# Graph-attention kernel in raw Bass: set-up of the constant matrices (identity, quadrant blocks) and its split between the Pool and Vector engines

A Trainium2 kernel in raw Bass, reviewed for correctness before it was run.

## The reference

~~~python
import numpy as np
import jax
import jax.numpy as jnp
def _softmax(x, axis=-1):
    return jax.nn.softmax(x, axis=axis)
def _gelu(x):
    return jax.nn.gelu(x, approximate=True)
def _silu(x):
    return jax.nn.silu(x)
def _sigmoid(x):
    return jax.nn.sigmoid(x)
def _layernorm(x, axis=-1, eps=1e-5):
    m = jnp.mean(x, axis=axis, keepdims=True)
    v = jnp.var(x, axis=axis, keepdims=True)
    return (x - m) / jnp.sqrt(v + eps)
def _scatter_add(tgt, idx, src, axis=0):
    return tgt.at[idx].add(src)
def _segment_sum(src, seg, n):
    return jax.ops.segment_sum(src, seg, n)
kernel_name = 'mk_adj_preln_d1_adj_256_747664'
def setup_inputs(seed: int = 0):
    np.random.seed(seed)
    _w = jnp.asarray
    def _rec_inputs():
        import jax
        import jax.numpy as jnp
        _gk = jax.random.key(seed)
        x = -0.0005207 + 1.001 * jax.random.normal(jax.random.fold_in(_gk, 1), (8192, 256), jnp.float32)
        _a = jax.random.bernoulli(jax.random.fold_in(_gk, 2), 0.00195312, (8192, 8192))
        _a = jnp.logical_or(_a, jnp.swapaxes(_a, -1, -2))
        _a = jnp.logical_or(_a, jnp.eye(8192, dtype=bool))
        adj = _a.astype(jnp.int32)
        return x, adj
    x, adj = _rec_inputs()
    def _L0_gnn_setup():
        import jax, jax.numpy as jnp
        import numpy as np
        N, D, H = (8192, 256, 128)
        NEG_BIG = -1000000000.0
        LEAKY_SLOPE = 0.01
        key = jax.random.key(seed)
        ks = jax.random.split(key, 6)
        inlayer = jax.random.normal(ks[0], (N, D), jnp.float32)
        inlayer2 = jax.random.normal(ks[1], (N, D), jnp.float32)
        adj_mat = jax.random.randint(ks[2], (N, N), 0, 2, jnp.int32)
        W = jax.random.uniform(ks[3], (H, D), jnp.float32, -1.0, 1.0) * np.float32(np.sqrt(6.0 / (D + H)))
        b = jnp.zeros((H,), jnp.float32)
        w1 = jax.random.uniform(ks[4], (H,), jnp.float32, -1.0, 1.0) * np.float32(np.sqrt(6.0 / (H + 1)))
        b1 = jnp.zeros((1,), jnp.float32)
        w2 = jax.random.uniform(ks[5], (H,), jnp.float32, -1.0, 1.0) * np.float32(np.sqrt(6.0 / (H + 1)))
        b2 = jnp.zeros((1,), jnp.float32)
        return {'inlayer': inlayer, 'inlayer2': inlayer2, 'adj_mat': adj_mat, 'W': W, 'b': b, 'w1': w1, 'b1': b1, 'w2': w2, 'b2': b2}
    _L0_gnn_all = _L0_gnn_setup()
    _L0_gnn_in = {k: v for k, v in _L0_gnn_all.items() if k in ('inlayer2', 'W', 'b', 'w1', 'b1', 'w2', 'b2', )}
    del _L0_gnn_all
    return {
        "x": x,
        "adj": adj,
        "L0_gnn_inlayer2": _L0_gnn_in["inlayer2"],
        "L0_gnn_W": _L0_gnn_in["W"],
        "L0_gnn_b": _L0_gnn_in["b"],
        "L0_gnn_w1": _L0_gnn_in["w1"],
        "L0_gnn_b1": _L0_gnn_in["b1"],
        "L0_gnn_w2": _L0_gnn_in["w2"],
        "L0_gnn_b2": _L0_gnn_in["b2"],
    }
def reference(x, adj, L0_gnn_inlayer2, L0_gnn_W, L0_gnn_b, L0_gnn_w1, L0_gnn_b1, L0_gnn_w2, L0_gnn_b2):
    import jax
    import jax.numpy as jnp
    def _L0_gnn_ref(inlayer, inlayer2, adj_mat, W, b, w1, b1, w2, b2):
        import jax, jax.numpy as jnp
        import numpy as np
        N, D, H = (8192, 256, 128)
        NEG_BIG = -1000000000.0
        LEAKY_SLOPE = 0.01
        h = inlayer2 @ W.T + b
        f1 = h @ w1 + b1
        f2 = h @ w2 + b2
        logits = f1[:, None] + f2[None, :]
        bias_mat = NEG_BIG * (1.0 - (adj_mat > 0).astype(jnp.float32))
        coefs = jax.nn.softmax(jax.nn.leaky_relu(logits, LEAKY_SLOPE) + bias_mat, axis=-1)
        vals = coefs @ inlayer
        return vals
    h = jnp.maximum(_layernorm(x, axis=-1), 0.0)
    x = x + _L0_gnn_ref(h, L0_gnn_inlayer2, adj, L0_gnn_W, L0_gnn_b, L0_gnn_w1, L0_gnn_b1, L0_gnn_w2, L0_gnn_b2)
    return x
_drawn_inputs = setup_inputs
def setup_inputs(seed=0):
    import zlib
    import numpy as np
    out = dict(_drawn_inputs(seed))
    spreads = {'L0_gnn_b': (0.0, 0.657)}
    factors = {}
    for name, (base, spread) in spreads.items():
        noise = np.random.default_rng([zlib.crc32(name.encode()), seed]).standard_normal(out[name].shape)
        drawn = base * np.exp(spread * noise) if base else spread * noise
        out[name] = jnp.asarray(drawn.astype(out[name].dtype))
    for name, factor in factors.items():
        out[name] = (out[name] * factor).astype(out[name].dtype)
    return out
~~~

## The kernel before

This version failed with a data race:

~~~text
RaceCondition: Serialization hazard (Pool instruction with Q7 core 2 writing SBUF partitions 32-47 then Pool instruction with Q7 core 0 writing SBUF partitions 32-47): the earlier instruction is Pool instruction #9 and engine Pool is only synchronized with Pool instructions through #7 when the current instruction issues; two Q7 cores both reading, or both writing, the same 16 SBUF partitions at the same time can corrupt data and hang the Pool engine (seen on trn2 hardware). Make the Pool engine wait for the earlier instruction's completion before it issues the current one.
Earlier instruction:
I-209 :  PL TensorScalarAffineSelect out=[dt.float32@ident_set:[[128, 128], [1, 128]]] in=[R[Pool_val_1065353216_210], dt.float32@ident_set:[[128, 128], [1, 128]]] base=0 pattern=[[-1, 128]] channel_multiplier=1 compare_op=AluOpType.not_equal fill_value=nan  update:S[ident_ready]++1
Current instruction:
I-213 :  PL Memset out=[dt.float32@quads_set+4128:[[128, 32], [1, 32]]] mode=Const constant=1065353216  update:S[quads_ready]++1
~~~

~~~python
from contextlib import ExitStack
import concourse.bass as bass
from concourse import mybir
ALU = mybir.AluOpType
ACT = mybir.ActivationFunctionType
AX = mybir.AxisListType
F32 = mybir.dt.float32
F16 = mybir.dt.float16
BF16 = mybir.dt.bfloat16
I32 = mybir.dt.int32
P = 128
B = 32
Q = P // B
SLOPE = 0.01
EPS = 1e-5
H_SCALE = 2.0 ** 11
W_SCALE = 2.0 ** 15
def graph_attention(nc, x, adj, inlayer2, W, b, w1, b1, w2, b2, out):
    N, D = x.shape
    HID = W.shape[0]
    ROWS = N // P
    CHUNK = 4096
    NCH = N // CHUNK
    CQ = CHUNK // Q
    MC = CQ // B
    TS = 8
    NS = ROWS // TS
    SC = MC // TS
    SQ = TS * B
    DV = D + 1
    DVP = D + 2
    HD = D // P
    HALF = TS // 2
    RAW = (TS * 2 * DVP - TS * 2 * D) // 2
    assert HID == P and D == 2 * P and NCH == 2 and SC == Q == 4 and NS == 8
    adj_q = adj.rearrange("(i g r) (c q n) -> i c q r g n", g=Q, r=B, q=Q, n=CQ)
    x_rows = x.rearrange("(i p) d -> i p d", p=P)
    out_rows = out.rearrange("(i p) d -> i p d", p=P)
    x_q = x.rearrange("(c q k t s) d -> c k q s t d", c=NCH, q=Q, k=SC, t=TS)
    in2_q = inlayer2.rearrange("(c q k t s) d -> c k q s t d", c=NCH, q=Q, k=SC, t=TS)
    with ExitStack() as ctx:
        def sb(name, shape, dt):
            return ctx.enter_context(nc.sbuf_tensor(name, shape, dt))
        def sem(name):
            return ctx.enter_context(nc.semaphore(name))
        H = sb("H", [P, ROWS, 2, DVP], F16)
        b_all = sb("b_all", [P, NCH * CQ], F32)
        adj_sb = sb("adj_sb", [P, NCH, Q * CQ], I32)
        mask = sb("mask", [P, NCH, Q * CQ], BF16)
        wgt = sb("wgt", [P, NCH, Q, CQ], F32)
        wT = sb("wT", [P, 4, TS, P], F32)
        w_lo = sb("w_lo", [P, 4, TS, P], F16)
        gc = sb("gc", [P, 2, Q * ROWS], F32)
        neg_c = sb("neg_c", [P, Q * ROWS], F32)
        x_res = sb("x_res", [P, 2, D], F32)
        o_sb = sb("o_sb", [P, 2, D], F32)
        h_mean = sb("h_mean", [P, D], F32)
        no_nb = sb("no_nb", [P, 2], F32)
        den = sb("den", [P, 2], F32)
        r_den = sb("r_den", [P, 2], F32)
        h_f32 = sb("h_f32", [P, 2, HALF, D], F32)
        ident = sb("ident", [P, P], F32)
        quads = sb("quads", [P, P], F32)
        pick = sb("pick", [P, Q, P], F32)
        same = sb("same", [P, B], F32)
        W_sb = sb("W_sb", [P, D], F32)
        w12 = sb("w12", [P, 2], F32)
        b_col = sb("b_col", [P, 1], F32)
        b12 = sb("b12", [1, 2], F32)
        ones = sb("ones", [P, P], F32)
        b_rep = sb("b_rep", [P, P], F32)
        U = sb("U", [P, HD, 2], F32)
        cst = sb("cst", [P, 2], F32)
        f_col = sb("f_col", [P, ROWS, 2], F32)
        stats = sb("stats", [P, ROWS, 6], F32)
        mv = sb("mv", [P, ROWS, 2], F32)
        tiny = sb("tiny", [P, 8], F32)
        f2_rel = sb("f2_rel", [P, ROWS], F32)
        t_row = sb("t_row", [P, ROWS], F32)
        low = sb("low", [P, 2, ROWS], F32)
        minus_half = sb("minus_half", [P, TS], F32)
        var_eps = sb("var_eps", [P, ROWS], F32)
        rstd = sb("rstd", [P, ROWS], F32)
        D_big = sb("D_big", [P, ROWS], F32)
        D_inv = sb("D_inv", [P, ROWS], F32)
        D_parts = sb("D_parts", [P, ROWS, 2], F16)
        D_inv_parts = sb("D_inv_parts", [P, ROWS, 2], F16)
        h_mul = sb("h_mul", [P, ROWS], F32)
        h_add = sb("h_add", [P, ROWS], F32)
        h_sum = sb("h_sum", [2, D], F32)
        rp = ctx.enter_context(nc.psum_tensor("rp", [P, 2, CQ], F32))
        acc = ctx.enter_context(nc.psum_tensor("acc", [P, 2, 512], F32))
        small = ctx.enter_context(nc.psum_tensor("small", [P, 2, 512], F32))
        t_ps = small[:, 0, :]
        hm_ps = small[:, 0, 0:D]
        fc_ps = small[:, 1, 0:2 * ROWS]
        cst_ps = small[:, 1, 2 * ROWS:2 * ROWS + 2]
        U_ps = small[:, 1, 2 * ROWS + 2:2 * ROWS + 2 + 2 * HD]
        fm_ps = small[0:1, 1, 256:256 + P]
        F_ps = small[:, 1, 384:385]
        hs_ps = small[0:2, 1, 0:D]
        b_ps = rp[:, :, :].rearrange("p a n -> p (a n)")
        w_hi = wT[:, :, :, :].rearrange("p a t i -> p (a t i)").bitcast(BF16).rearrange(
            "p (a t i e) -> p a t i e", a=4, t=TS, e=2)[:, :, :, :, 1]
        def in2_stage(k):
            slot = wgt[:, k // 2, :, :].rearrange("p g n -> p (g n)") if k < 4 else \
                adj_sb[:, (k - 4) // 2, :].bitcast(F32)
            return slot[:, (k % 2) * TS * D:(k % 2 + 1) * TS * D].rearrange("p (t d) -> p t d", d=D)
        def x_stage(k):
            room = H[:, TS * k:TS * (k + 1), :, :].rearrange("p t a d -> p (t a d)").bitcast(F32)
            return room[:, RAW:RAW + TS * D].rearrange("p (t d) -> p t d", d=D)
        in2T = wT[:, :, :, :].rearrange("p (a h) t i -> p a h (t i)", h=HD)
        f2_blocks = w_lo[:, :, :, :].rearrange("p a t i -> p (a t i)").bitcast(F32).rearrange(
            "p (j s) -> p j s", s=B)
        small_loaded = sem("small_loaded")
        in2_loaded = [sem(f"in2_loaded{i}") for i in range(NS)]
        xs_loaded = [sem(f"xs_loaded{i}") for i in range(NS)]
        zeroed = sem("zeroed")
        ident_ready = sem("ident_ready")
        quads_ready = sem("quads_ready")
        ones_ready = sem("ones_ready")
        b_rep_ready = sem("b_rep_ready")
        pick_ready = sem("pick_ready")
        u_ps_ready = sem("u_ps_ready")
        u_ready = sem("u_ready")
        in2T_ps_ready = sem("in2T_ps_ready")
        in2T_act = sem("in2T_act")
        in2T_dve = sem("in2T_dve")
        f_strip_done = sem("f_strip_done")
        dve_step = sem("dve_step")
        f_max_part = sem("f_max_part")
        fm_ps_ready = sem("fm_ps_ready")
        f_max_ready = sem("f_max_ready")
        F_ps_ready = sem("F_ps_ready")
        f2_rel_ready = sem("f2_rel_ready")
        blocks_ready = sem("blocks_ready")
        b_ps_ready = sem("b_ps_ready")
        b_ready = sem("b_ready")
        low_ready = sem("low_ready")
        t_ps_ready = sem("t_ps_ready")
        gc_exp = sem("gc_exp")
        gc_ready = sem("gc_ready")
        D_exp = sem("D_exp")
        d_parts_ready = sem("d_parts_ready")
        var_ready = sem("var_ready")
        rstd_ready = sem("rstd_ready")
        h_affine_ready = sem("h_affine_ready")
        h_ready = sem("h_ready")
        hi_ready = sem("hi_ready")
        lo_ready = sem("lo_ready")
        h_sum_done = sem("h_sum_done")
        h_sum_ready = sem("h_sum_ready")
        h_mean_ps_ready = sem("h_mean_ps_ready")
        h_mean_ready = sem("h_mean_ready")
        adj_loaded = [sem(f"adj_loaded{c}") for c in range(NCH)]
        m_ready = sem("m_ready")
        r_ready = sem("r_ready")
        p_ready = sem("p_ready")
        t_ready = sem("t_ready")
        lo_split = sem("lo_split")
        mm_done = sem("mm_done")
        x_loaded = [sem(f"x_loaded{i}") for i in range(2)]
        fin_step = sem("fin_step")
        o_ready = sem("o_ready")
        o_stored = [sem(f"o_stored{i}") for i in range(2)]
        def row_tiles(eng, body):
            body(0, 0, 0)
            with eng.Fori(0, ROWS // 2 - 1) as v:
                body(2 * v + 1, 1, v)
                body(2 * v + 2, 0, v + 1)
            body(ROWS - 1, 1, ROWS // 2 - 1)
        def is_row(I, n):
            return type(I) is int and I == n
        block = ctx.enter_context(nc.Block())
        def load_strip(eng, stage, source, k, signal, quadrants):
            for q in quadrants:
                eng.dma_start(stage[B * q:B * (q + 1), :, :], source[k // SC, k % SC, q]).then_inc(signal, 16)
        def load_adj(eng, I, c, quadrants):
            for q in quadrants:
                eng.dma_start(adj_sb[B * q:B * (q + 1), c, :].rearrange("p (g n) -> p g n", g=Q),
                              adj_q[I, c, q]).then_inc(adj_loaded[c], 16)
        def first_loads(eng, quadrants):
            for k in range(NS):
                load_strip(eng, in2_stage(k), in2_q, k, in2_loaded[k], quadrants)
            for k in range(2):
                load_strip(eng, x_stage(k), x_q, k, xs_loaded[k], quadrants)
        def second_loads(eng, quadrants):
            eng.wait_ge(in2T_ps_ready, HD * 6)
            load_adj(eng, 0, 0, quadrants)
            for k in range(2, 5):
                load_strip(eng, x_stage(k), x_q, k, xs_loaded[k], quadrants)
        def third_loads(eng, quadrants):
            eng.wait_ge(in2T_ps_ready, HD * 8)
            load_adj(eng, 0, 1, quadrants)
            for k in range(5, NS):
                load_strip(eng, x_stage(k), x_q, k, xs_loaded[k], quadrants)
        @block.sync
        def _(sp):
            sp.dma_start(W_sb[:, :], W).then_inc(small_loaded, 16)
            sp.dma_start(w12[:, 0:1], w1.rearrange("(h o) -> h o", o=1)).then_inc(small_loaded, 16)
            sp.dma_start(w12[:, 1:2], w2.rearrange("(h o) -> h o", o=1)).then_inc(small_loaded, 16)
            sp.dma_start(b_col[:, :], b.rearrange("(h o) -> h o", o=1)).then_inc(small_loaded, 16)
            sp.dma_start(b12[:, 0:1], b1.rearrange("(h o) -> h o", o=1)).then_inc(small_loaded, 16)
            sp.dma_start(b12[:, 1:2], b2.rearrange("(h o) -> h o", o=1)).then_inc(small_loaded, 16)
            first_loads(sp, (0, 1))
            second_loads(sp, (0, 1))
            third_loads(sp, (0, 1))
            sp.dma_start(x_res[:, 0, :], x_rows[0]).then_inc(x_loaded[0], 16)
            def body(I, par, half):
                if not is_row(I, ROWS - 1):
                    for c in range(NCH):
                        sp.wait_ge(m_ready, 2 * I + (c + 1))
                        load_adj(sp, I + 1, c, (0, 1))
                if not is_row(I, 0):
                    sp.wait_ge(o_ready, I)
                    sp.dma_start(out_rows[I - 1], o_sb[:, 1 - par, :]).then_inc(o_stored[1 - par], 16)
                if not is_row(I, ROWS - 1):
                    sp.dma_start(x_res[:, 1 - par, :], x_rows[I + 1]).then_inc(x_loaded[1 - par], 16)
            row_tiles(sp, body)
            sp.wait_ge(o_ready, ROWS)
            sp.dma_start(out_rows[ROWS - 1], o_sb[:, 1, :]).then_inc(o_stored[1], 16)
            for i in range(2):
                sp.wait_ge(o_stored[i], 16 * ROWS // 2)
        @block.gpsimd
        def _(pool):
            nc.gpsimd.memset(ident[:, :], 0.0).then_inc(zeroed, 1)
            nc.gpsimd.memset(quads[:, :], 0.0).then_inc(zeroed, 1)
            nc.gpsimd.memset(minus_half[:, :], -0.5).then_inc(zeroed, 1)
            pool.wait_ge(zeroed, 3)
            nc.gpsimd.affine_select(out=ident[:, :], in_=ident[:, :], compare_op=ALU.not_equal, fill=1.0, base=0,
                                    pattern=[[-1, P]], channel_multiplier=1).then_inc(ident_ready, 1)
            for q in range(Q):
                nc.gpsimd.memset(quads[B * q:B * (q + 1), B * q:B * (q + 1)], 1.0).then_inc(quads_ready, 1)
            def rstds(k):
                pool.wait_ge(var_ready, k + 1)
                nc.gpsimd.tensor_tensor(rstd[:, TS * k:TS * (k + 1)], var_eps[:, TS * k:TS * (k + 1)],
                                        minus_half[:, :], ALU.pow).then_inc(rstd_ready, 1)
            def low_of_values(n):
                pool.wait_ge(h_ready, HALF * (n + 1))
                pool.wait_ge(hi_ready, n + 1)
                nc.gpsimd.tensor_tensor(H[:, HALF * n:HALF * (n + 1), 1, 0:D], h_f32[:, n % 2, :, :],
                                        H[:, HALF * n:HALF * (n + 1), 0, 0:D], ALU.subtract).then_inc(lo_ready, 1)
            def low_of_weights(I, k):
                pool.wait_ge(t_ready, 8 * I + (k + 1))
                nc.gpsimd.tensor_tensor(w_lo[:, k % 4, :, :], wT[:, k % 4, :, :], w_hi[:, k % 4, :, :],
                                        ALU.subtract).then_inc(lo_split, 1)
            for k in range(NS):
                rstds(k)
                low_of_values(2 * k)
                low_of_values(2 * k + 1)
                if k >= 1:
                    low_of_weights(0, k - 1)
            low_of_weights(0, NS - 1)
            with pool.Fori(1, ROWS) as I:
                for k in range(NS):
                    low_of_weights(I, k)
        @block.scalar
        def _(act):
            first_loads(act, (2, 3))
            for k in range(NS):
                act.wait_ge(in2T_ps_ready, HD * k + 1)
                if k >= 2:
                    act.wait_ge(f_strip_done, k - 1)
                nc.scalar.copy(in2T[:, k % 2, 0, :], rp[:, 0, :]).then_inc(in2T_act, 1)
                if k == 6:
                    second_loads(act, (2, 3))
            third_loads(act, (2, 3))
            act.wait_ge(f2_rel_ready, 1)
            nc.scalar.activation(D_big[:, :], f2_rel[:, :], ACT.Exp, scale=SLOPE).then_inc(D_exp, 1)
            nc.scalar.activation(D_inv[:, :], f2_rel[:, :], ACT.Exp, scale=-SLOPE).then_inc(D_exp, 1)
            act.wait_ge(t_ps_ready, 1)
            for kind in range(2):
                nc.scalar.activation(gc[:, kind, :].rearrange("p (c q m) -> p q c m", c=NCH, q=Q),
                                     t_ps.rearrange("p (q e c m) -> p q e c m", q=Q, e=2, c=NCH)[:, :, kind, :, :],
                                     ACT.Exp).then_inc(gc_exp, 1)
            act.wait_ge(b_ps_ready, 1)
            nc.scalar.activation(b_all[:, :], b_ps, ACT.Exp, scale=1.0 - SLOPE).then_inc(b_ready, 1)
            def relu_part(I, g, c):
                nc.scalar.activation(rp[:, g % 2, :], b_all[:, c * CQ:(c + 1) * CQ], ACT.Relu,
                                     scale=gc[:, 0, bass.ds(Q * I + g, 1)],
                                     bias=neg_c[:, bass.ds(Q * I + g, 1)]).then_inc(r_ready, 1)
            def mask_part(I, c):
                act.wait_ge(adj_loaded[c], 64 * I + 64)
                nc.scalar.activation(mask[:, c, :], adj_sb[:, c, :], ACT.Relu, scale=W_SCALE).then_inc(m_ready, 1)
            def values(k):
                act.wait_ge(h_affine_ready, k + 1)
                for j in range(TS * k, TS * (k + 1)):
                    n = j // HALF
                    if j % HALF == 0 and n >= 2:
                        act.wait_ge(hi_ready, n - 1)
                        act.wait_ge(lo_ready, n - 1)
                    nc.scalar.activation(h_f32[:, n % 2, j % HALF, :], x_stage(k)[:, j % TS, :], ACT.Relu,
                                         scale=h_mul[:, j:j + 1], bias=h_add[:, j:j + 1]).then_inc(h_ready, 1)
            mask_part(0, 0)
            act.wait_ge(gc_ready, 1)
            act.wait_ge(b_ready, 1)
            relu_part(0, 0, 0)
            relu_part(0, 1, 0)
            for n in range(2, 5):
                if n == 2:
                    values(0)
                act.wait_ge(p_ready, n - 1)
                relu_part(0, n % Q, n // Q)
            act.wait_ge(m_ready, 1)
            load_adj(act, 1, 0, (2, 3))
            mask_part(0, 1)
            act.wait_ge(m_ready, 2)
            load_adj(act, 1, 1, (2, 3))
            def body(I):
                for u in range(NS):
                    c, g = divmod(u, Q)
                    if is_row(I, 0) and u + 1 < NS:
                        values(u + 1)
                    n = u + 5
                    if n < 2 * Q:
                        act.wait_ge(p_ready, 8 * I + (n - 1))
                        act.nop(nofuse=True)
                        relu_part(I, n % Q, n // Q)
                    elif not is_row(I, ROWS - 1):
                        act.wait_ge(p_ready, 8 * I + (n - 1))
                        act.nop(nofuse=True)
                        relu_part(I + 1, n % Q, n // Q - NCH)
                    if g == 1 and not is_row(I, ROWS - 1):
                        mask_part(I + 1, c)
                    if g == 3 and not (is_row(I, ROWS - 1) or is_row(I, ROWS - 2)):
                        act.wait_ge(m_ready, 2 * I + (c + 3))
                        load_adj(act, I + 2, c, (2, 3))
            body(0)
            with act.Fori(1, ROWS - 2) as I:
                body(I)
            body(ROWS - 2)
            body(ROWS - 1)
        @block.vector
        def _(dve):
            steps = [0]
            def then_wait(ins):
                steps[0] += 1
                ins.then_inc(dve_step, 1)
                dve.wait_ge(dve_step, steps[0])
            nc.vector.memset(ones[:, :], 1.0).then_inc(ones_ready, 1)
            dve.wait_ge(ones_ready, 1)
            dve.wait_ge(small_loaded, 6 * 16)
            nc.vector.tensor_scalar(b_rep[:, :], ones[:, :], b_col[:, 0:1], None, ALU.mult).then_inc(b_rep_ready, 1)
            dve.wait_ge(ident_ready, 1)
            for q in range(Q):
                nc.vector.tensor_copy(pick[:, q, :].rearrange("p (a r) -> p a r", a=Q),
                                      ident[:, B * q:B * (q + 1)].unsqueeze(1).broadcast_to([P, Q, B])
                                      ).then_inc(pick_ready, 1)
            nc.vector.tensor_reduce(same[:, :], ident[:, :].rearrange("p (q s) -> p s q", q=Q), AX.X,
                                    ALU.add).then_inc(pick_ready, 1)
            dve.wait_ge(u_ps_ready, 1)
            nc.vector.tensor_copy(cst[:, :], cst_ps).then_inc(u_ready, 1)
            nc.vector.tensor_copy(U[:, :, :].rearrange("p h o -> p (h o)"), U_ps).then_inc(u_ready, 1)
            for k in range(NS):
                dve.wait_ge(in2T_ps_ready, HD * k + 2)
                if k >= 2:
                    dve.wait_ge(f_strip_done, k - 1)
                nc.vector.tensor_copy(in2T[:, k % 2, 1, :], rp[:, 1, :]).then_inc(in2T_dve, 1)
            def strip_stats(k):
                dve.wait_ge(xs_loaded[k], 64)
                for j in range(TS * k, TS * (k + 1)):
                    ins = nc.vector.bn_stats(out=stats[:, j, :], in_=x_stage(k)[:, j % TS, :])
                then_wait(ins)
                for j in range(TS * k, TS * (k + 1)):
                    ins = nc.vector.bn_aggr(out=mv[:, j, :], in_=stats[:, j, :])
                then_wait(ins)
                nc.vector.tensor_scalar(var_eps[:, TS * k:TS * (k + 1)], mv[:, TS * k:TS * (k + 1), 1], EPS, None,
                                        ALU.add).then_inc(var_ready, 1)
            dve.wait_ge(u_ready, 2)
            dve.wait_ge(f_strip_done, NS)
            then_wait(nc.vector.tensor_copy(f_col[:, :, :].rearrange("p j o -> p (j o)"), fc_ps))
            nc.vector.reduce_max(tiny[:, 0:1], f_col[:, :, 1], AX.X).then_inc(f_max_part, 1)
            dve.wait_ge(fm_ps_ready, 1)
            nc.vector.reduce_max(tiny[0:1, 1:2], fm_ps, AX.X).then_inc(f_max_ready, 1)
            then_wait(nc.vector.tensor_tensor(tiny[:, 4:5], cst[:, 0:1], cst[:, 1:2], ALU.add))
            dve.wait_ge(F_ps_ready, 1)
            then_wait(nc.vector.tensor_copy(tiny[:, 2:3], F_ps))
            nc.vector.tensor_scalar(f2_rel[:, :], f_col[:, :, 1], tiny[:, 2:3], None,
                                    ALU.subtract).then_inc(f2_rel_ready, 1)
            then_wait(nc.vector.tensor_tensor(tiny[:, 5:6], tiny[:, 4:5], tiny[:, 2:3], ALU.add))
            then_wait(nc.vector.tensor_scalar(t_row[:, :], f_col[:, :, 0], tiny[:, 5:6], 1.0 - SLOPE, ALU.add, ALU.mult))
            nc.vector.tensor_scalar(low[:, 0, :], t_row[:, :], 0.0, None, ALU.min).then_inc(low_ready, 1)
            nc.vector.tensor_scalar(low[:, 1, :], t_row[:, :], -1.0, 0.0, ALU.mult, ALU.min).then_inc(low_ready, 1)
            dve.wait_ge(f2_rel_ready, 1)
            dve.wait_ge(pick_ready, Q + 1)
            nc.vector.tensor_tensor(f2_blocks, f2_rel[:, :].unsqueeze(2).broadcast_to([P, ROWS, B]),
                                    same[:, :].unsqueeze(1).broadcast_to([P, ROWS, B]),
                                    ALU.mult).then_inc(blocks_ready, 1)
            dve.wait_ge(gc_exp, 2)
            then_wait(nc.vector.tensor_scalar(gc[:, :, :], gc[:, :, :], W_SCALE, None, ALU.mult))
            nc.vector.tensor_scalar(neg_c[:, :], gc[:, 1, :], -1.0, None, ALU.mult).then_inc(gc_ready, 1)
            dve.wait_ge(D_exp, 2)
            then_wait(nc.vector.tensor_scalar(D_big[:, :], D_big[:, :], H_SCALE, None, ALU.mult))
            nc.vector.tensor_copy(D_parts[:, :, 0], D_big[:, :])
            then_wait(nc.vector.tensor_copy(D_inv_parts[:, :, 0], D_inv[:, :]))
            nc.vector.tensor_tensor(D_parts[:, :, 1], D_big[:, :], D_parts[:, :, 0], ALU.subtract)
            then_wait(nc.vector.tensor_tensor(D_inv_parts[:, :, 1], D_inv[:, :], D_inv_parts[:, :, 0], ALU.subtract))
            def affine(k):
                at = slice(TS * k, TS * (k + 1))
                dve.wait_ge(rstd_ready, k + 1)
                then_wait(nc.vector.tensor_tensor(h_mul[:, at], rstd[:, at], D_big[:, at], ALU.mult))
                nc.vector.scalar_tensor_tensor(out=h_add[:, at], in0=mv[:, at, 0], scalar=-1.0, in1=h_mul[:, at],
                                               op0=ALU.mult, op1=ALU.mult).then_inc(h_affine_ready, 1)
            def high_of_values(n):
                at = slice(HALF * n, HALF * (n + 1))
                dve.wait_ge(h_ready, HALF * (n + 1))
                nc.vector.tensor_copy(H[:, at, :, D], D_parts[:, at, :])
                nc.vector.tensor_copy(H[:, at, 0, 0:D], h_f32[:, n % 2, :, :]).then_inc(hi_ready, 1)
            def weights(I, g, c):
                dve.wait_ge(r_ready, 8 * I + (Q * c + g + 1))
                dve.wait_ge(m_ready, 2 * I + (c + 1))
                nc.vector.scalar_tensor_tensor(out=wgt[:, c, g, :], in0=rp[:, g % 2, :],
                                               scalar=gc[:, 1, bass.ds(Q * I + g, 1)],
                                               in1=mask[:, c, g * CQ:(g + 1) * CQ], op0=ALU.add,
                                               op1=ALU.min).then_inc(p_ready, 1)
            def turn(I, k):
                c, s = divmod(k, SC)
                dve.wait_ge(p_ready, 8 * I + Q * (c + 1))
                if not (is_row(I, 0) and k < 4):
                    dve.wait_ge(mm_done, 8 * I + (k - 3) if k >= 3 else 8 * I - (3 - k))
                nc.vector.transpose(wT[:, k % 4, :, :].rearrange("p t (g r) -> p g t r", g=Q),
                                    wgt[:, c, :, s * SQ:(s + 1) * SQ]).then_inc(t_ready, 1)
            def finish(I, par, half):
                dve.wait_ge(mm_done, 8 * I + 8)
                nc.vector.tensor_scalar(no_nb[:, par:par + 1], acc[:, par, D:DV], 0.0, None,
                                        ALU.is_equal).then_inc(fin_step, 1)
                dve.wait_ge(fin_step, 4 * I + 1)
                nc.vector.tensor_tensor(den[:, par:par + 1], acc[:, par, D:DV], no_nb[:, par:par + 1],
                                        ALU.add).then_inc(fin_step, 1)
                dve.wait_ge(fin_step, 4 * I + 2)
                nc.vector.reciprocal(r_den[:, par:par + 1], den[:, par:par + 1]).then_inc(fin_step, 1)
                dve.wait_ge(fin_step, 4 * I + 3)
                dve.wait_ge(x_loaded[par], 16 * half + 16)
                nc.vector.scalar_tensor_tensor(out=x_res[:, par, :], in0=acc[:, par, 0:D], scalar=r_den[:, par:par + 1],
                                               in1=x_res[:, par, :], op0=ALU.mult, op1=ALU.add).then_inc(fin_step, 1)
                dve.wait_ge(fin_step, 4 * I + 4)
                dve.wait_ge(o_stored[par], 16 * half)
                nc.vector.scalar_tensor_tensor(out=o_sb[:, par, :], in0=h_mean[:, :], scalar=no_nb[:, par:par + 1],
                                               in1=x_res[:, par, :], op0=ALU.mult, op1=ALU.add).then_inc(o_ready, 1)
            strip_stats(0)
            affine(0)
            weights(0, 0, 0)
            weights(0, 1, 0)
            high_of_values(0)
            high_of_values(1)
            weights(0, 2, 0)
            weights(0, 3, 0)
            strip_stats(1)
            affine(1)
            def body(I, par, half):
                for u in range(NS):
                    c, g = divmod(u, Q)
                    if c == 0:
                        weights(I, g, 1)
                    elif not is_row(I, ROWS - 1):
                        weights(I + 1, g, 0)
                    turn(I, u)
                    if is_row(I, 0):
                        if u + 2 < NS:
                            strip_stats(u + 2)
                            affine(u + 2)
                        if u + 1 < NS:
                            high_of_values(2 * u + 2)
                            high_of_values(2 * u + 3)
                    if u == 3 and not is_row(I, 0):
                        finish(I - 1, 1 - par, half - 1 + par)
                if is_row(I, 0):
                    dve.wait_ge(h_sum_done, 1)
                    nc.vector.tensor_scalar(h_sum[:, :], hs_ps, 1.0 / (H_SCALE * N), None,
                                            ALU.mult).then_inc(h_sum_ready, 1)
                    dve.wait_ge(h_mean_ps_ready, 1)
                    then_wait(nc.vector.tensor_copy(h_mean[:, :], hm_ps))
            row_tiles(dve, body)
            finish(ROWS - 1, 1, ROWS // 2 - 1)
        @block.tensor
        def _(pe):
            pe.wait_ge(small_loaded, 6 * 16)
            pe.wait_ge(b_rep_ready, 1)
            pe.matmul(cst_ps, b_rep[:, :], w12[:, :], start=True, stop=False)
            pe.matmul(cst_ps, ones[0:1, :], b12[:, :], start=False, stop=True)
            for h in range(HD):
                mm = pe.matmul(U_ps[:, 2 * h:2 * h + 2], W_sb[:, h * P:(h + 1) * P], w12[:, :], start=True, stop=True)
            mm.then_inc(u_ps_ready, 1)
            pe.wait_ge(ident_ready, 1)
            def in2_transposes(k):
                pe.wait_ge(in2_loaded[k], 64)
                for h in range(HD):
                    if k >= 1:
                        pe.wait_ge(in2T_act if h == 0 else in2T_dve, k)
                    for t in range(TS):
                        mm = pe.transpose(rp[:, h, t * P:(t + 1) * P], in2_stage(k)[:, t, h * P:(h + 1) * P],
                                          ident[:, :])
                    mm.then_inc(in2T_ps_ready, 1)
            def f_of_strip(k):
                pe.wait_ge(in2T_act, k + 1)
                pe.wait_ge(in2T_dve, k + 1)
                for t in range(TS):
                    j = TS * k + t
                    for h in range(HD):
                        mm = pe.matmul(fc_ps[:, 2 * j:2 * j + 2], in2T[:, k % 2, h, t * P:(t + 1) * P], U[:, h, :],
                                       start=(h == 0), stop=(h == HD - 1))
                mm.then_inc(f_strip_done, 1)
            in2_transposes(0)
            pe.wait_ge(u_ready, 2)
            for k in range(NS):
                if k + 1 < NS:
                    in2_transposes(k + 1)
                f_of_strip(k)
            pe.wait_ge(f_max_part, 1)
            pe.transpose(fm_ps, tiny[:, 0:1], ident[:, :]).then_inc(fm_ps_ready, 1)
            pe.wait_ge(f_max_ready, 1)
            pe.matmul(F_ps, ones[0:1, :], tiny[0:1, 1:2], start=True, stop=True).then_inc(F_ps_ready, 1)
            pe.wait_ge(low_ready, 2)
            pe.wait_ge(pick_ready, Q + 1)
            for q in range(Q):
                mm = pe.matmul(t_ps[:, 2 * ROWS * q:2 * ROWS * (q + 1)], pick[:, q, :],
                               low[:, :, :].rearrange("p e j -> p (e j)"), start=True, stop=True)
            mm.then_inc(t_ps_ready, 1)
            pe.wait_ge(blocks_ready, 1)
            pe.wait_ge(quads_ready, Q)
            for n in range(4):
                mm = pe.matmul(b_ps[:, n * 512:(n + 1) * 512], quads[:, :],
                               f2_blocks[:, n * 16:(n + 1) * 16, :].rearrange("p j s -> p (j s)"),
                               start=True, stop=True)
            mm.then_inc(b_ps_ready, 1)
            def products(I, par, k):
                pe.wait_ge(t_ready, 8 * I + (k + 1))
                for t in range(TS):
                    j = TS * k + t
                    for part in range(2):
                        pe.matmul(acc[:, par, 0:DV], w_hi[:, k % 4, t, :], H[:, j, part, 0:DV],
                                  start=(j == 0 and part == 0), stop=False)
                pe.wait_ge(lo_split, 8 * I + (k + 1))
                for t in range(TS):
                    j = TS * k + t
                    mm = pe.matmul(acc[:, par, 0:DV], w_lo[:, k % 4, t, :], H[:, j, 0, 0:DV],
                                   start=False, stop=(j == ROWS - 1))
                mm.then_inc(mm_done, 1)
            def sum_of_values(k):
                for j in range(TS * k, TS * (k + 1)):
                    for part in range(2):
                        mm = pe.matmul(hs_ps, D_inv_parts[:, j, :], H[:, j, part, 0:D],
                                       start=(j == 0 and part == 0), stop=(j == ROWS - 1 and part == 1))
                return mm
            def body(I, par, half):
                for k in range(NS):
                    if k == NS - 1:
                        pe.wait_ge(o_ready, I)
                    if is_row(I, 0):
                        pe.wait_ge(hi_ready, 2 * k + 2)
                        pe.wait_ge(lo_ready, 2 * k + 2)
                    products(I, par, k)
                    if is_row(I, 0):
                        mm = sum_of_values(k)
                if is_row(I, 0):
                    mm.then_inc(h_sum_done, 1)
                    pe.wait_ge(h_sum_ready, 1)
                    pe.matmul(hm_ps, ones[0:2, :], h_sum[:, :], start=True, stop=True).then_inc(h_mean_ps_ready, 1)
            row_tiles(pe, body)
_INS = ["x", "adj", "L0_gnn_inlayer2", "L0_gnn_W", "L0_gnn_b", "L0_gnn_w1", "L0_gnn_b1", "L0_gnn_w2", "L0_gnn_b2"]
def kernel(**inputs):
    import numpy as np
    import concourse.bacc as bacc
    from concourse.bass_utils import run_bass_kernel_spmd
    nc = bacc.Bacc("TRN2", target_bir_lowering=False, num_devices=1)
    arrays, args = {}, []
    for name in _INS:
        a = np.ascontiguousarray(inputs[name])
        arrays[f"in_{name}_dram"] = a
        args.append(nc.dram_tensor(f"in_{name}_dram", a.shape, mybir.dt.from_np(a.dtype), kind="ExternalInput").ap())
    out = nc.dram_tensor("out_0_dram", inputs["x"].shape, F32, kind="ExternalOutput").ap()
    graph_attention(nc, *args, out)
    r = run_bass_kernel_spmd(nc, [arrays], core_ids=[0])
    return r.results[0]["out_0_dram"]
~~~

## The change

The kernel computes a pre-layernorm graph-attention layer with explicit semaphores. Leaky-relu softmax weights are factored into row and column exponentials, masked by adjacency, transposed in 32x32 blocks, split into high and low halves, and multiplied with a scaled fp16 value matrix. This version moves the construction of the block-diagonal `quads` matrix from Pool to the Vector engine. Pool then no longer issues 32-partition memsets whose Q7 cores write partitions that another core wrote just before. The zero fill is waited on through `then_wait`, the four blocks count up `quads_ready`, and Pool's `zeroed` wait drops from 3 to 2.

~~~diff
--- before.py
+++ after.py
@@ -223,15 +223,12 @@
                 sp.wait_ge(o_stored[i], 16 * ROWS // 2)
         @block.gpsimd
         def _(pool):
             nc.gpsimd.memset(ident[:, :], 0.0).then_inc(zeroed, 1)
-            nc.gpsimd.memset(quads[:, :], 0.0).then_inc(zeroed, 1)
             nc.gpsimd.memset(minus_half[:, :], -0.5).then_inc(zeroed, 1)
-            pool.wait_ge(zeroed, 3)
+            pool.wait_ge(zeroed, 2)
             nc.gpsimd.affine_select(out=ident[:, :], in_=ident[:, :], compare_op=ALU.not_equal, fill=1.0, base=0,
                                     pattern=[[-1, P]], channel_multiplier=1).then_inc(ident_ready, 1)
-            for q in range(Q):
-                nc.gpsimd.memset(quads[B * q:B * (q + 1), B * q:B * (q + 1)], 1.0).then_inc(quads_ready, 1)
             def rstds(k):
                 pool.wait_ge(var_ready, k + 1)
                 nc.gpsimd.tensor_tensor(rstd[:, TS * k:TS * (k + 1)], var_eps[:, TS * k:TS * (k + 1)],
                                         minus_half[:, :], ALU.pow).then_inc(rstd_ready, 1)
@@ -337,8 +334,11 @@
                 steps[0] += 1
                 ins.then_inc(dve_step, 1)
                 dve.wait_ge(dve_step, steps[0])
             nc.vector.memset(ones[:, :], 1.0).then_inc(ones_ready, 1)
+            then_wait(nc.vector.memset(quads[:, :], 0.0))
+            for q in range(Q):
+                nc.vector.memset(quads[B * q:B * (q + 1), B * q:B * (q + 1)], 1.0).then_inc(quads_ready, 1)
             dve.wait_ge(ones_ready, 1)
             dve.wait_ge(small_loaded, 6 * 16)
             nc.vector.tensor_scalar(b_rep[:, :], ones[:, :], b_col[:, 0:1], None, ALU.mult).then_inc(b_rep_ready, 1)
             dve.wait_ge(ident_ready, 1)
~~~

## The check

The check is the build for the chip, then a run in the instruction-level simulator with its race detector on. The run must end, and the outputs must be finite and agree with the reference within bounds. The ways it can end:

A. it passes
B. a data race: two accesses to the same memory (SBUF, PSUM or DRAM) that nothing orders, a PSUM bank conflict among them
C. a semaphore race: a wait that different increments can meet, or an increment or clear that is not ordered with a wait and can change what the wait sees
D. deadlock or hang: instructions wait on each other for ever, whether the build finds the cycle, the simulator stops, or the run times out
E. NaN or inf turns up in an output or on the way
F. wrong values: finite, but they differ from the reference by more than the check allows
G. a read of memory that was never written or still holds another tile's data, or an access out of bounds
H. the build refuses the kernel: no space, an operand or instruction that the hardware rules do not allow, or a check of the builder such as low-precision accumulation
I. the chip stops the program with an error

## The review, before the run

**Changed code.** `zeroed` now gets two increments (`ident`, `minus_half`) and Pool waits for 2. `then_wait(nc.vector.memset(quads[:, :], 0.0))` orders the zero fill before the four block memsets. `quads_ready` reaches 4 and PE waits for `Q`. `steps[0]` counts the extra step consistently, since every `then_wait` is in straight-line code. Every remaining Pool instruction spans 128 partitions from 0, so each Q7 core stays on its own 16. The reported hazard is gone.

**Build.** The earlier version reached the simulator with the same allocations. These come to about 209,200 bytes per partition, under the usable 208 KiB. PSUM is `rp` 4 banks, `acc` 2, `small` 2.

**Prelude, safe.**
- `in2_stage` in `wgt`/`adj_sb`: adjacency loads wait `in2T_ps_ready` at 12 and 16.
- `in2T` double buffer: `f_strip_done >= k-1`. The `rp` halves sit in separate banks, guarded by `in2T_act`/`in2T_dve`.
- `small[:, 1]`: PE waits `u_ready` 2 before writing `fc_ps`, `f_max_part` before writing `fm_ps` and `f_max_ready` before writing `F_ps`.
- `f2_blocks` in `w_lo`: Pool writes only after `t_ready`, which follows the `b_ps` matmuls.
- `x_stage` under `H`: four H tiles cover words 0–1031 and x tile 4 starts at word 1040. Overwriting waits on `h_ready`.

**Steady state, safe on paper.** Relu n waits for `p_ready` n-1, so its `rp` slot is free. Mask rewrites follow the matching `weights`. `adj_loaded` gets 64 per row and chunk, and the next load waits on `m_ready`. `acc` reuse is held by `o_ready >= I`. Stores total 32 per slot.

**Layouts and numerics.** Column `c*4096+q*1024+m*32+s` agrees across `adj_q`, `x_q`, `b_all`, `gc` and the block transpose. Weights stay at or below 2^15. H is roughly 10^4, inside fp16.

**Least trusted: the row-0 hand-off between Pool and Vector.** Pool's order is:

`rstds(0), low_of_values(0), low_of_values(1), rstds(1), low_of_values(2), low_of_values(3), low_of_weights(0,0), rstds(2), ...`

`low_of_values(2)` executes `pool.wait_ge(hi_ready, n + 1)`, that is `hi_ready >= 3`. Only `high_of_values` on Vector increments `hi_ready`, once per call.

Vector's order before the row loop, from `affine(0)` on and with the `weights` calls left out, is `affine(0)`, `high_of_values(0)`, `high_of_values(1)`, `strip_stats(1)`, `affine(1)`. That leaves `hi_ready = 2`. `affine(1)` needs `rstd_ready >= 2`, which Pool can give.

In `body(0)` at u = 0, after `weights` and `turn`, Vector runs `strip_stats(u + 2)` and `affine(u + 2)` first. Only then does it run `high_of_values(2 * u + 2)`. `affine(2)` waits `dve.wait_ge(rstd_ready, k + 1)`, that is 3.

`rstd_ready` is incremented only by Pool's `rstds`, and the third increment is `rstds(2)`. That sits behind `low_of_values(2)`, which needs `hi_ready` 3. The third `hi_ready` is `high_of_values(2)`, which sits behind `affine(2)`. Each engine waits on an instruction queued after the other's wait.

ScalarE cannot break this. `values(1)` can run, because `h_affine_ready` is 2 and its `hi_ready`/`lo_ready` needs are at most 2. That lifts `h_ready` to 16 and satisfies the `h_ready >= 12` half of Pool's wait, but ScalarE never increments `hi_ready` or `rstd_ready`. PE finishes its high-part products for k = 0 and stops at `lo_split >= 1`, since `low_of_weights(0,0)` is also behind the stuck wait.

The earlier version had the same order, but its race stopped the run at the first Pool instructions. No earlier race, uninitialised read or bank conflict was found on the path to this point. A repair would run `rstds(k + 1)` ahead of `low_of_values(2 * k)` on Pool, or put `high_of_values` before `affine(u + 2)` on Vector.

Chances: A 2%, B 3%, C 1%, D 90%, E 1%, F 1%, G 1%, H 1%, I 0%.

Forecast: D.

## The result

The version deadlocked.

~~~text
DeadlockException: Deadlock detected!
simulate(): machine quiescent with 47 timeline(s) still parked — deadlock:
  core 0 I-1832: parked on DeviceAcquire { device: Engine { engine: PE, component: WAIT_STAGE }, role: OTHER, parts: DeviceParts { mask: 65535, mode: 0 } }
  core 0 I-1832: parked on SemWait { wait: SyncWait { sync_type: semaphore, id: 160, ant_name: Some("lo_split"), wait_mode: sem_ge_imm, wait_value: Some(1), wait_reg: None }, receive_overhead_ns: 29 }
  core 0 I-1833: parked on DeviceAcquire { device: Engine { engine: PE, component: WAIT_STAGE }, role: OTHER, parts: DeviceParts { mask: 65535, mode: 0 } }
  core 0 I-1834: parked on DeviceAcquire { device: Engine { engine: PE, component: WAIT_STAGE }, role: OTHER, parts: DeviceParts { mask: 65535, mode: 0 } }
  core 0 I-1835: parked on DeviceAcquire { device: Engine { engine: PE, component: WAIT_STAGE }, role: OTHER, parts: DeviceParts { mask: 65535, mode: 0 } }
  core 0 I-1836: parked on DeviceAcquire { device: Engine { engine: PE, component: WAIT_STAGE }, role: OTHER, parts: DeviceParts { mask: 65535, mode: 0 } }
  core 0 I-1837: parked on DeviceAcquire { device: Engine { engine: PE, component: WAIT_STAGE }, role: OTHER, parts: DeviceParts { mask: 65535, mode: 0 } }
  core 0 I-1838: parked on DeviceAcquire { device: Engine { engine: PE, component: WAIT_STAGE }, role: OTHER, parts: DeviceParts { mask: 65535, mode: 0 } }
  core 0 I-1839: parked on DeviceAcquire { device: Engine { engine: PE, component: WAIT_STAGE }, role: OTHER, parts: DeviceParts { mask: 65535, mode: 0 } }
  core 0 I-1849: parked on DeviceA
~~~

## The repair

A later version passed the same check. Against the failing version:

~~~diff
--- before.py
+++ after.py
@@ -241,8 +241,10 @@
                 pool.wait_ge(t_ready, 8 * I + (k + 1))
                 nc.gpsimd.tensor_tensor(w_lo[:, k % 4, :, :], wT[:, k % 4, :, :], w_hi[:, k % 4, :, :],
                                         ALU.subtract).then_inc(lo_split, 1)
+            rstds(0)
             for k in range(NS):
-                rstds(k)
+                if k + 1 < NS:
+                    rstds(k + 1)
                 low_of_values(2 * k)
                 low_of_values(2 * k + 1)
                 if k >= 1:
@@ -441,27 +443,33 @@
             affine(0)
             weights(0, 0, 0)
             weights(0, 1, 0)
+            strip_stats(1)
             high_of_values(0)
             high_of_values(1)
+            affine(1)
             weights(0, 2, 0)
             weights(0, 3, 0)
-            strip_stats(1)
-            affine(1)
             def body(I, par, half):
                 for u in range(NS):
                     c, g = divmod(u, Q)
+                    if g == 0:
+                        turn(I, u)
+                        if not is_row(I, 0) or c == 1:
+                            dve.wait_ge(t_ready, 8 * I + u)
                     if c == 0:
                         weights(I, g, 1)
                     elif not is_row(I, ROWS - 1):
                         weights(I + 1, g, 0)
-                    turn(I, u)
+                    if g > 0:
+                        turn(I, u)
                     if is_row(I, 0):
                         if u + 2 < NS:
                             strip_stats(u + 2)
-                            affine(u + 2)
                         if u + 1 < NS:
                             high_of_values(2 * u + 2)
                             high_of_values(2 * u + 3)
+                        if u + 2 < NS:
+                            affine(u + 2)
                     if u == 3 and not is_row(I, 0):
                         finish(I - 1, 1 - par, half - 1 + par)
                 if is_row(I, 0):
~~~

## Which parts matter

Each of these was run through the same check:

- the repair without its part at lines 244 to 245 (from `for k in range(NS):`) of the failing version: passed the check
- the repair without its part at lines 444 to 449 (from `high_of_values(0)`) of the failing version: passed the check
- only the part of the repair at lines 244 to 245 (from `for k in range(NS):`) of the failing version: failed with a data race ("RaceCondition: Single-core race (core 0) / WRITE(wgt) without proper synchronization with prior op READ(wgt) which is DVE instruction #265, but this WRITE is only synchronized with DVE instructions through #264. / Prior Instruction I-1289 : DVE StreamTranspose wait:S[mm_done]>=R[DVE_tmp_1286] out=[dt.float32@wT_set+2048:[[4096, 128], [32, 4], [128, 8], [1, 32]]] in=[dt.float32@wgt_set+4608:[[8192, 128], [1024, 4], [1, 256]]]  update:S[t_ready]++1")
- only the part of the repair at lines 453 to 453 (from `if c == 0:`) of the failing version: failed with a data race ("RaceCondition: Single-core race (core 0) / WRITE(wT) without proper synchronization with prior op WRITE(wT) which is DVE instruction #87, but this WRITE is only synchronized with DVE instructions through #85. / Prior Instruction I-887 : DVE StreamTranspose wait:S[p_ready]>=4 out=[dt.float32@wT_set:[[4096, 128], [32, 4], [128, 8], [1, 32]]] in=[dt.float32@wgt_set:[[8192, 128], [1024, 4], [1, 256]]]  update:S[t_ready]++1")
- the repair without its part at lines 457 to 457 (from `turn(I, u)`) of the failing version: failed with a data race ("RaceCondition: Single-core race (core 0) / WRITE(wT) without proper synchronization with prior op READ(wT) which is PE instruction #272, but this WRITE is only synchronized with PE instructions through #270. / Prior Instruction I-1846 :  PE Matmult out=[dt.float32@acc_set:[[1024, 128], [1, 257]]] in=[dt.float16@H_set+258:[[33024, 128], [1, 257]], dt.bfloat16@wT_set+1:[[8192, 128], [2, 128]]] start_tensor_calc=False stop_tensor_calc=False tile_size=(128, 128) tile_position=(0, 0) ")
- the repair without its part at lines 461 to 461 (from `affine(u + 2)`) of the failing version: failed with a data race ("RaceCondition: Single-core race (core 0) / WRITE(h_mul) without proper synchronization with prior op READ(h_mul) which is DVE instruction #107, but this WRITE is only synchronized with DVE instructions through #106. / Prior Instruction I-914 : DVE TensorScalarPtr wait:S[dve_step]>=19 out=[dt.float32@h_add_set+16:[[64, 128], [1, 8]]] in=[dt.float32@mv_set+32:[[128, 128], [2, 8]], -1, dt.float32@h_mul_set+16:[[64, 128], [1, 8]]] op0=AluOpType.mult reverse0=False op1=AluOpType.mult reverse1=False apply_transpose=False is_tensor_scalar_addr=False is_scalar_t")

## Why

The fault is a cycle between Pool and Vector in row 0. The changed lines that build `quads` have no part in it.

Pool's code order is `rstds(0)`, `low_of_values(0)`, `low_of_values(1)`, `rstds(1)`, `low_of_values(2)`, `low_of_values(3)`, `low_of_weights(0, 0)`, `rstds(2)`. Vector's code order from `affine(0)` on, with the `weights` calls left out, is `affine(0)`, `high_of_values(0)`, `high_of_values(1)`, `strip_stats(1)`, `affine(1)`. In `body(0)` at u = 0 it goes on with `weights`, `turn`, `strip_stats(2)`, `affine(2)`, `high_of_values(2)`.

`low_of_values(2)` runs `pool.wait_ge(hi_ready, n + 1)`, which needs 3. Only `high_of_values` raises `hi_ready`, and two calls have run. The third call stands behind `affine(2)`.

`affine(2)` runs `dve.wait_ge(rstd_ready, k + 1)`, which also needs 3. Only `rstds` raises it, and the third call stands behind `low_of_values(2)`. So Pool waits for Vector and Vector waits for Pool.

`low_of_weights(0, 0)` is also behind Pool's stuck wait, so `lo_split` stays 0. The printed message shows PE parked on `lo_split` with `wait_value: Some(1)`. The Pool and Vector entries are not in the part printed.

The earlier version had the same order, but its race stopped it at a `quads` memset.

**What removes the deadlock.** Two parts of the repair each break the cycle. Pool runs `rstds(k + 1)` ahead of `low_of_values(2 * k)`. Vector runs `affine(u + 2)` after the two `high_of_values` calls.

The repair without the Pool part passed, so the Vector changes suffice for the deadlock; by reading, the move of `affine(u + 2)` is the one that breaks the cycle. The Pool part alone got as far as a transpose with a register-held `mm_done` target, which exists only in the row loop. It had therefore passed the cycle as well.

**A second fault behind the first.** The Pool part alone then raced on `wgt`. The prior read has input offset 4608 = 4096 + 512, so c = 1 and s = 2: `turn(I, 6)`.

The next writer of chunk 1 is `weights(I + 1, 0, 1)`, first in the next row's body. It waits `r_ready >= 8(I + 1) + 5`. The relu that gives this count waited only for `p_ready >= 8I + 11`, which is `weights(I + 1, 2, 0)`, issued just before `turn(I, 6)`. That matches #264 against #265.

The repair's `dve.wait_ge(t_ready, 8 * I + u)` closes this. At u = 0 it needs `8 * I`, so `turn(I - 1, 7)` has finished.

**What the other runs show.** Lines 444 to 449 are not needed: the repair without them passed. Three runs fail on calls made twice and say little about need:
- Adding only the part at 453 leaves the old `turn(I, u)` in place, so `turn(0, 0)` writes `wT` twice.
- Leaving out 457 does the same, and the message shows PE reading that slot for j = 0.
- Leaving out 461 keeps the old `affine` call. The read named is at `h_mul_set+16`, which is k = 2, and this fits the added call running it again.

**Not settled.** By reading, one of the two reorders plus the `t_ready` wait ahead of `weights(I, 0, 1)` may be enough (not run). Whether `turn` must move ahead of `weights`, and the Vector reorder without the `t_ready` wait, were not run.

## On a chip

The deadlock would hang a chip too: by the code's order both waits can never be met, and the Trainium skill's "Debugging Trainium Hangs" lists an unsatisfiable set of semaphore waits as a cause of hangs. For the `wgt` race behind it, nothing shown measures a Vector write overtaking an earlier Vector read, so harm on a chip is not established.

## The review in hindsight

The letter and the cause were right. The deciding step was to write Pool's and Vector's row-0 calls in order and count: "`low_of_values(2)` executes `pool.wait_ge(hi_ready, n + 1)`, that is `hi_ready >= 3`", set against `affine(2)` needing `rstd_ready` 3. The predicted PE stop at `lo_split >= 1` is what the tool printed.

There is one real flaw. "Steady state, safe on paper" lists `rp`, `mask`, `adj_sb`, `acc` and the stores, but never asks what orders a new `weights` write of `wgt` after the `turn` that read that chunk. Tracing `weights(I + 1, 0, 1)` back through `r_ready` and `p_ready` ends at `weights(I + 1, 2, 0)`, before `turn(I, 6)` and `turn(I, 7)`.

For that reason the first suggested repair, the Pool reorder, does not pass by itself: that part alone failed with the `wgt` race. The second suggestion, the Vector reorder alone, was not run.

## What to carry to other kernels

When two engines hand work to each other in both directions, list each engine's calls in program order and compare, for every wait, the count already issued with the count needed. Do this again when a fix removes an early failure, because code behind it may never have run: here a race hid a deadlock, and the deadlock hid another race. For a buffer rewritten on the engine that also reads it, follow the writer's waits back to the last instruction they prove finished, above all from one iteration to the next, whether the loop is unrolled or not.
